# A change to a kernel

A Trainium2 kernel in raw Bass. Each change is traced through the code before it is run; then its result is given, and at the end why.

## The inputs

From the reference program:

~~~python
kernel_name = 'mk_macaron_d1_jaxref_r8_867f2d'
_drawn_inputs = setup_inputs
def setup_inputs(seed: int=0):
    np.random.seed(seed)
    _w = jnp.asarray
    def _L0_attn_setup():
        import jax, jax.numpy as jnp
        import numpy as np
        B, L, D = (2, 256, 128)
        H, HD = (16, 64)
        LD = 32
        key = jax.random.key(seed)
        ks = jax.random.split(key, 6)
        s = lambda fan_in: 1.0 / np.sqrt(fan_in)
        x_bld = jax.random.normal(ks[0], (B, L, D), dtype=jnp.float32)
        Wq = jax.random.normal(ks[1], (D, H, HD), dtype=jnp.float32) * s(D)
        Wkv_down = jax.random.normal(ks[2], (D, LD), dtype=jnp.float32) * s(D)
        Wk_up = jax.random.normal(ks[3], (LD, H, HD), dtype=jnp.float32) * s(LD)
        Wv_up = jax.random.normal(ks[4], (LD, H, HD), dtype=jnp.float32) * s(LD)
        Wout = jax.random.normal(ks[5], (H, HD, D), dtype=jnp.float32) * s(H * HD)
        return {'x_bld': x_bld, 'Wq': Wq, 'Wkv_down': Wkv_down, 'Wk_up': Wk_up, 'Wv_up': Wv_up, 'Wout': Wout}
    _L0_attn_in = _L0_attn_setup()
    def _L0_ffn_setup():
        import jax, jax.numpy as jnp
        import numpy as np
        INT4_QMAX = 7.0
        def simulate_quantize_int4(w):
            scale = jnp.max(jnp.abs(w)) / INT4_QMAX
            q = jnp.clip(jnp.round(w / scale), -8.0, 7.0)
            return q * scale
        key = jax.random.key(seed)
        k_x, k_w, k_bias, k_a, k_b = jax.random.split(key, 5)
        d_in, features, rank = (128, 128, 16)
        x = jax.random.normal(k_x, (4, 1024, d_in), dtype=jnp.float32)
        kernel = jax.random.normal(k_w, (d_in, features), dtype=jnp.float32)
        bias = jax.random.normal(k_bias, (features,), dtype=jnp.float32)
        a = jax.random.normal(k_a, (d_in, rank), dtype=jnp.float32) * (1.0 / np.sqrt(d_in))
        b = jax.random.normal(k_b, (rank, features), dtype=jnp.float32) * 0.01
        return {'x': x, 'kernel': kernel, 'bias': bias, 'a': a, 'b': b}
    _L0_ffn_in = _L0_ffn_setup()
    _d = {'L0_attn_x_bld': _L0_attn_in['x_bld'], 'L0_attn_Wq': _L0_attn_in['Wq'], 'L0_attn_Wkv_down': _L0_attn_in['Wkv_down'], 'L0_attn_Wk_up': _L0_attn_in['Wk_up'], 'L0_attn_Wv_up': _L0_attn_in['Wv_up'], 'L0_attn_Wout': _L0_attn_in['Wout'], 'L0_ffn_kernel': _L0_ffn_in['kernel'], 'L0_ffn_bias': _L0_ffn_in['bias'], 'L0_ffn_a': _L0_ffn_in['a'], 'L0_ffn_b': _L0_ffn_in['b']}
    _x0 = _d['L0_attn_x_bld']
    _d['L0_attn_x_bld'] = jax.random.normal(jax.random.fold_in(jax.random.key(seed), 1), (16, 512, 128), dtype=_x0.dtype)
    del _x0
    return _d
def setup_inputs(seed=0):
    import zlib
    import numpy as np
    out = dict(_drawn_inputs(seed))
    spreads = {}
    factors = {'L0_ffn_a': 8.0, 'L0_ffn_b': 8.0}
    for name, (base, spread) in spreads.items():
        noise = np.random.default_rng([zlib.crc32(name.encode()), seed]).standard_normal(out[name].shape)
        drawn = base * np.exp(spread * noise) if base else spread * noise
        out[name] = jnp.asarray(drawn.astype(out[name].dtype))
    for name, factor in factors.items():
        out[name] = (out[name] * factor).astype(out[name].dtype)
    return out
~~~

## The kernel

This version passes the check below. Parts that the changes do not touch are left out, as marked.

~~~python
from contextlib import ExitStack
import concourse.bass as bass
from concourse import mybir
F32 = mybir.dt.float32
F32R = mybir.dt.float32r
ALU = mybir.AluOpType
ACT = mybir.ActivationFunctionType
AX = mybir.AxisListType
P = 128
B, L, D = 16, 512, 128
H, HD, LD = 16, 64, 32
RANK = 16
TT = L // P
HG = P // LD
G = H // HG
EPS = 1e-5
QMAX = 7.0
MASKED = -3.0e38
ROUND = 1.5 * 2.0 ** 23
KS = 3 * LD
KM = KS + 1
F_UNITS = 9
HALF = H // 2
RING = 3
MAX_TILES = HALF * TT
A_DELAY = 6
A_ORDER = ([(0, i) for i in range(MAX_TILES)] + [(1, i) for i in range(A_DELAY)] + [(0, None)]
           + [(1, i) for i in range(A_DELAY, MAX_TILES)] + [(1, None)])
A_UNITS = len(A_ORDER)
A_TURNS = A_UNITS // RING
MAX_T = [A_ORDER.index((half, None)) for half in range(2)]
T_UNITS = 3
STEPS = G * TT
SCORES = STEPS * HG
DMA = 16
Q_DMAS = 3 * HG
def wait_batch(eng, sem, t, off, per, k):
    if isinstance(t, int):
        if t * per + off * per + k > 0:
            eng.wait_ge(sem, t * per + off * per + k)
    else:
        eng.wait_ge(sem, t * per + (off * per + k))
def nth(par):
    return DMA // 2, DMA - DMA // 2 * par
def units_of(s):
    first, n = 2, STEPS - 2
    return [] if s < first else list(range((s - first) * (A_UNITS - 1) // n, (s - first + 1) * (A_UNITS - 1) // n))
FRONT_AT = {1: 0, 2: 1, 4: 2, 5: 3, 6: 4, 7: 5, 8: 6, 9: 7, 10: 8}
TAIL_AT = {3: 0, 5: 1, 6: 2}
def macaron_block(nc, x, wq, wkv_down, wk_up, wv_up, wout, ffn_w, ffn_bias, ffn_a, ffn_b, out):
    ctx = ExitStack()
    with ctx:
        def sb(name, shape, dt=F32):
            return ctx.enter_context(nc.sbuf_tensor(name, shape, dt))
        def sem(name):
            return ctx.enter_context(nc.semaphore(name))
# ... lines 57 to 84 left out
        x1_back = sb("x1_back", [P, TT, D])
        x2 = sb("x2", [P, TT, D])
        x2b = sb("x2b", [P, TT, D])
        x3 = sb("x3", [P, TT, D])
# ... lines 89 to 92 left out
        t_stats = sb("t_stats", [P, TT, 6])
        t_mv = sb("t_mv", [P, TT, 2])
        t_var = sb("t_var", [P, TT])
        t_rstd = sb("t_rstd", [P, TT])
        xn = sb("xn", [P, TT, D])
        xn_t = sb("xn_t", [P, L])
        xn3 = sb("xn3", [P, TT, D])
        xn3_t = sb("xn3_t", [P, L])
        q_high = sb("q_high", [P, G, L], F32R)
        q_low = sb("q_low", [P, G, L], F32R)
        lat_staged = sb("lat_staged", [P, TT, LD])
# ... lines 104 to 106 left out
        lat = [sb(f"lat{i}", [P, TT, LD]) for i in range(2)]
        maxima = sb("maxima", [P, H * TT])
        max_t = [sb(f"max_t{i}", [HALF * TT, P], F32R) for i in range(2)]
        probs = [sb(f"probs{i}", [P, HG, L]) for i in range(2)]
        den = sb("den", [P, L])
        den_inv = sb("den_inv", [P, L])
        den_spread = sb("den_spread", [P, G, L])
        y_sb = sb("y_sb", [P, G, L])
        banks = [ctx.enter_context(nc.psum_tensor(f"bank{i}", [P, L], F32)) for i in range(8)]
        ring, (aux, score0, score1, y_bank, den_bank) = banks[:RING], banks[RING:]
        scores = [score0, score1]
        w_loaded = sem("w_loaded")
# ... lines 119 to 129 left out
        f_full = sem("f_full")
        f_free = sem("f_free")
        qh_made = sem("qh_made")
        kh_made = sem("kh_made")
        x1_saved = [sem("x1_saved0"), sem("x1_saved1")]
        x1_loaded = sem("x1_loaded")
        q_stacked = [sem("q_stacked0"), sem("q_stacked1")]
        keys_landed = sem("keys_landed")
        lat_landed = sem("lat_landed")
# ... lines 139 to 142 left out
        exp_done = sem("exp_done")
        p_ready = sem("p_ready")
        pv_done = sem("pv_done")
        y_free = sem("y_free")
        den_free = sem("den_free")
        den_made = sem("den_made")
        y_normed = sem("y_normed")
        t_dve = sem("t_dve")
        t_moments = sem("t_moments")
        t_pool = sem("t_pool")
        t_rstd_made = sem("t_rstd_made")
        x2b_made = sem("x2b_made")
        t_normed = sem("t_normed")
        t_full = sem("t_full")
        t_free = sem("t_free")
        out_stored = sem("out_stored")
        waits_passed = sem("waits_passed")
        def wait_batch_alone(eng, sem, t, off, per, k):
            wait_batch(eng, sem, t, off, per, k)
            eng.sem_inc(waits_passed, 1)
        def stages(t):
            known = isinstance(t, int)
            return [not known or 0 <= t + off < B for off in (0, 1, 2, -1)]
        LOOP_FROM, LOOP_TO = 2, B - 4
        def rounds(eng, one_round):
            for t in range(-2, LOOP_FROM):
                one_round(t, t % 2)
            with eng.Fori(LOOP_FROM, LOOP_TO, 2) as t:
                one_round(t, 0)
                one_round(t + 1, 1)
            for t in range(LOOP_TO, B + 1):
                one_round(t, t % 2)
        block = ctx.enter_context(nc.Block())
        @block.sync
        def _(sp):
# ... lines 178 to 188 left out
            def one_round(t, par):
                attend, top, prep, end = stages(t)
                def place_max(half):
                    wait_batch_alone(sp, a_free[MAX_T[half] % RING], t, 1 - half, A_TURNS, MAX_T[half] // RING + 1)
                    dst = q_stack[(1 + half + par) % 2][KS:KM, half * HALF:(half + 1) * HALF, :]
                    sp.dma_start(dst.rearrange("o h (i q) -> o (h i) q", q=P).bitcast(F32),
                                 max_t[half][:].bitcast(F32)).then_inc(max_landed[half], DMA)
                if attend:
                    place_max(1)
                if end:
                    wait_batch_alone(sp, x1_saved[1 - par], t, -1, *nth(1 - par))
                    wait_batch_alone(sp, t_free, t, -2, T_UNITS, 1)
                    sp.dma_start(x1_back[:], out_tiles[t - 1]).then_inc(x1_loaded, DMA)
                if not isinstance(t, int) or t + 3 < B:
                    wait_batch_alone(sp, f_normed, t, 1, 2, 1)
                    wait_batch_alone(sp, xb_made, t, 1, 1, 1)
                    sp.dma_start(x_in[:, 1 - par], x_tiles[t + 3]).then_inc(x_loaded[1 - par], DMA)
# ... lines 206 to 224 left out
                if prep:
                    wait_batch_alone(sp, f_free, t, 2, F_UNITS, 8)
                    wait_batch_alone(sp, s_full, t, 0, SCORES, SCORES)
                    sp.dma_start(keys[par][0:KS, :].bitcast(F32), keys_staged[:].bitcast(F32)).then_inc(keys_landed, DMA)
                    stack_queries(1)
                    wait_batch_alone(sp, f_free, t, 2, F_UNITS, 9)
                    wait_batch_alone(sp, pv_done, t, 0, STEPS, STEPS)
                    sp.dma_start(lat[par][:], lat_staged[:]).then_inc(lat_landed, DMA)
            rounds(sp, one_round)
            sp.wait_ge(out_stored, DMA * B)
            for saved in x1_saved:
                sp.wait_ge(saved, DMA * B // 2)
        @block.gpsimd
        def _(pool):
# ... lines 239 to 252 left out
            def one_round(t, par):
                attend, top, prep, end = stages(t)
                def rstd(moments, per, k, off, mv, var, out_, chain, done):
                    wait_batch_alone(pool, moments, t, off, per, k)
                    nc.gpsimd.tensor_scalar(var, mv, EPS, None, ALU.add).then_inc(chain, 1)
                    wait_batch(pool, chain, t, off, per, k)
                    nc.gpsimd.tensor_tensor(out_, var, neg_half[:], ALU.pow).then_inc(done, 1)
                for s in range(STEPS):
                    if prep and s == 0:
                        wait_batch(pool, x_loaded[par], t, 2, *nth(par))
                        wait_batch(pool, f_free, t, 1, F_UNITS, 2)
                        nc.gpsimd.tensor_tensor(xb[:], x_in[:, par], half_bias[:, None, :].broadcast_to([P, TT, D]),
                                                ALU.add).then_inc(xb_made, 1)
                        rstd(f_moments, 2, 1, 2, f_mv[:, 0, :, 1], f_var[:, 0], f_rstd[:, 0], f_pool, f_rstd_made)
                    if attend:
                        n = min(P, L)
                        wait_batch_alone(pool, exp_done, t, 0, SCORES, HG * (s + 1))
                        diag = probs[s % 2][:, :, 0:n]
                        nc.gpsimd.affine_select(out=diag, in_=diag, compare_op=ALU.is_ge, fill=0.0, base=0,
                                                pattern=[[0, HG], [1, n]], channel_multiplier=-1).then_inc(p_ready, 1)
                    if end and s == 3:
                        rstd(t_moments, 1, 1, -1, t_mv[:, :, 1], t_var[:], t_rstd[:], t_pool, t_rstd_made)
                    if prep and s == 2:
                        rstd(f_moments, 2, 2, 2, f_mv[:, 1, :, 1], f_var[:, 1], f_rstd[:, 1], f_pool, f_rstd_made)
                    if end and s == 4:
                        wait_batch(pool, t_free, t, -1, T_UNITS, 1)
                        nc.gpsimd.tensor_tensor(x2b[:], x2[:], half_bias[:, None, :].broadcast_to([P, TT, D]),
                                                ALU.add).then_inc(x2b_made, 1)
            rounds(pool, one_round)
        @block.scalar
        def _(act):
            def one_round(t, par):
                attend, top, prep, end = stages(t)
                def read_max(half):
                    v = MAX_T[half]
                    wait_batch(act, a_full, t, 1 - half, A_UNITS, v + 1)
                    wait_batch(act, max_landed[half], t, 1 - half, DMA, 0)
                    nc.scalar.activation(max_t[half][:], ring[v % RING][0:MAX_TILES, 0:P], ACT.Copy,
                                         scale=-1.0).then_inc(a_free[v % RING], 1)
                def exp(s, e):
                    n = L - P * (s % TT)
                    u = HG * s + e
                    wait_batch(act, s_full, t, 0, SCORES, u + 1)
                    if e == 0:
                        wait_batch(act, pv_done, t, 0, STEPS, s - 1)
                    nc.scalar.activation(probs[s % 2][:, e, 0:n], scores[u % 2][:, 0:n], ACT.Exp).then_inc(exp_done, 1)
                def read_y(g):
                    wait_batch(act, pv_done, t, 0, STEPS, TT * (g + 1))
                    if g == 0:
                        wait_batch(act, t_full, t, -1, T_UNITS, 1)
                    nc.scalar.activation(y_sb[:, g, :], y_bank[:], ACT.Copy).then_inc(y_free, 1)
                if attend:
                    read_max(1)
                for s in range(STEPS):
                    if attend:
                        exp(s, 0)
                        exp(s, 1)
                    if top and MAX_T[0] in units_of(s):
                        read_max(0)
                    if attend:
                        exp(s, 2)
                        exp(s, 3)
                        if s and s % TT == 0:
                            read_y(s // TT - 1)
                    if end and s == 5:
                        wait_batch(act, t_full, t, -1, T_UNITS, 2)
                        nc.scalar.activation(xn3_t[:], aux[:], ACT.Copy).then_inc(t_free, 1)
                    if prep:
                        if s in (1, 4):
                            wait_batch(act, f_full, t, 2, F_UNITS, 1 if s == 1 else 3)
                            nc.scalar.activation(xn_t[:], aux[:], ACT.Copy).then_inc(f_free, 1)
                        if 5 <= s < 5 + G:
                            g = s - 5
                            wait_batch(act, f_full, t, 2, F_UNITS, 4 + g)
                            wait_batch(act, q_stacked[g // 2], t, 2, Q_DMAS * DMA, 0)
                            nc.scalar.activation(q_high[:, g, :], aux[:], ACT.Copy).then_inc(qh_made, 1)
                        if s == 9:
                            wait_batch(act, f_full, t, 2, F_UNITS, 8)
                            wait_batch(act, keys_landed, t, 2, DMA, 0)
                            nc.scalar.activation(keys_staged[:], aux[0:KS, :], ACT.Copy).then_inc(kh_made, 1)
                        if s == 10:
                            wait_batch(act, f_full, t, 2, F_UNITS, 9)
                            wait_batch(act, lat_landed, t, 2, DMA, 0)
                            nc.scalar.activation(lat_staged[:].rearrange("p i c -> p (i c)"), aux[:, 0:TT * LD],
                                                 ACT.Copy).then_inc(f_free, 1)
                if attend:
                    read_y(G - 1)
                    nc.scalar.activation(den[:], den_bank[:], ACT.Copy).then_inc(den_free, 1)
            rounds(act, one_round)
        @block.tensor
        def _(pe):
            pe.wait_ge(w_loaded, 11 * DMA)
            pe.wait_ge(const_made, 9 + G)
            for j in range(H // 2):
                nc.tensor.transpose(ring[j // 4][:, (j % 4) * P:(j % 4 + 1) * P], wq_in[:, j * P:(j + 1) * P], identity[:])
# ... lines 348 to 365 left out
            def one_round(t, par):
                attend, top, prep, end = stages(t)
                def score(s, e):
                    g, j = divmod(s, TT)
                    u = HG * s + e
                    if e == 0 and j == 0 and g % 2 == 0:
                        wait_batch(pe, max_landed[g // 2], t, 0, DMA, DMA)
                    wait_batch(pe, exp_done, t, 0, SCORES, u - 1)
                    nc.tensor.matmul(scores[u % 2][:, 0:L - P * j], keys[par][:, j * P:(j + 1) * P],
                                     q_stack[par][:, g * HG + e, j * P:L], start=True, stop=True).then_inc(s_full, 1)
                def weigh_latents(s):
                    g, j = divmod(s, TT)
                    wait_batch(pe, p_ready, t, 0, STEPS, s + 1)
                    if s == 0:
                        wait_batch(pe, lat_landed, t, 0, DMA, DMA)
                    if j == 0:
                        wait_batch(pe, y_free, t, 0, G, g)
                    for e in range(HG):
                        nc.tensor.matmul(y_bank[e * LD:(e + 1) * LD, j * P:L], lat[par][:, j, :],
                                         probs[s % 2][:, e, 0:L - P * j], start=(j == 0), stop=(j == TT - 1))
                def weigh_ones(s):
                    g, j = divmod(s, TT)
                    if s == 0:
                        wait_batch(pe, den_free, t, 0, 1, 0)
                    for e in range(HG):
                        last = nc.tensor.matmul(den_bank[e * LD:(e + 1) * LD, j * P:L], group_ones[:, g, :],
                                                probs[s % 2][:, e, 0:L - P * j], start=(s == 0), stop=(s == STEPS - 1))
                    last.then_inc(pv_done, 1)
                def max_unit(v):
                    half, i = A_ORDER[v]
                    off, bank = 1, ring[v % RING]
                    if v == MAX_T[1]:
                        off = 0
                    wait_batch(pe, a_free[v % RING], t, off, A_TURNS, v // RING)
                    if i is None:
                        for w in (v - 1, v - 2):
                            wait_batch(pe, a_free[w % RING], t, off, A_TURNS, w // RING + 1)
                        nc.tensor.transpose(bank[0:MAX_TILES, 0:P], maxima[:, half * MAX_TILES:(half + 1) * MAX_TILES],
                                            identity[:]).then_inc(a_full, 1)
                        return
                    if i == 0:
                        wait_batch(pe, q_stacked[half], t, 1, Q_DMAS * DMA, Q_DMAS * DMA)
                        if half == 0:
                            wait_batch(pe, keys_landed, t, 1, DMA, DMA)
                    h, j = half * HALF + i // TT, i % TT
                    nc.tensor.matmul(bank[:, 0:P * (j + 1)], q_stack[1 - par][0:KS, h, j * P:(j + 1) * P],
                                     keys[1 - par][0:KS, 0:P * (j + 1)], start=True, stop=True).then_inc(a_full, 1)
                def front_unit(u):
                    wait_batch(pe, f_free, t, 2, F_UNITS, u)
                    if end and u in (2, 3, 4):
                        wait_batch(pe, t_free, t, -1, T_UNITS, u - 1)
                    if u in (0, 2):
                        wait_batch(pe, f_normed, t, 2, 2, 1 + u // 2)
                        for i in range(TT):
                            last = nc.tensor.transpose(aux[:, i * P:(i + 1) * P], xn[:, i, :], identity[:])
                    elif u == 1:
                        for i in range(TT):
                            last = nc.tensor.matmul(aux[:, i * D:(i + 1) * D], xn_t[:, i * P:(i + 1) * P], w_ffn[:],
                                                    start=True, stop=True)
                    elif u < 7:
                        w = w_query[:, 2 * (u - 3):2 * (u - 2)].rearrange("p j e c -> p (j e c)")
                        last = nc.tensor.matmul(aux[:], w, xn_t[:], start=True, stop=True)
                    elif u == 7:
                        last = nc.tensor.matmul(aux[0:KS, :], wkv3[:].rearrange("p r c -> p (r c)"), xn_t[:],
                                                start=True, stop=True)
                    else:
                        for i in range(TT):
                            last = nc.tensor.matmul(aux[:, i * LD:(i + 1) * LD], xn_t[:, i * P:(i + 1) * P],
                                                    wkv3[:, 0, :], start=True, stop=True)
                    last.then_inc(f_full, 1)
                def tail_unit(u):
                    wait_batch(pe, t_free, t, -1, T_UNITS, u)
                    if prep:
                        wait_batch(pe, f_free, t, 2, F_UNITS, u + 2)
                    elif u == 0:
                        pe.wait_ge(f_free, F_UNITS * B)
                    if u == 0:
                        wait_batch(pe, y_normed, t, -1, 1, 1)
                        for i in range(TT):
                            for g in range(G):
                                last = nc.tensor.matmul(aux[:, i * D:(i + 1) * D], y_sb[:, g, i * P:(i + 1) * P],
                                                        w_out[:, g, :], start=(g == 0), stop=(g == G - 1))
                    elif u == 1:
                        wait_batch(pe, t_normed, t, -1, 1, 1)
                        for i in range(TT):
                            last = nc.tensor.transpose(aux[:, i * P:(i + 1) * P], xn3[:, i, :], identity[:])
                    else:
                        for i in range(TT):
                            last = nc.tensor.matmul(aux[:, i * D:(i + 1) * D], xn3_t[:, i * P:(i + 1) * P], w_ffn[:],
                                                    start=True, stop=True)
                    last.then_inc(t_full, 1)
                if attend:
                    max_unit(MAX_T[1])
                for s in range(STEPS):
                    tiles = units_of(s) if top else []
                    if attend:
                        score(s, 0)
                        score(s, 1)
                    for v in tiles[:2]:
                        max_unit(v)
                    if attend:
                        score(s, 2)
                        if s:
                            weigh_latents(s - 1)
                    for v in tiles[2:4]:
                        max_unit(v)
                    if attend:
                        score(s, 3)
                        if s:
                            weigh_ones(s - 1)
                    for v in tiles[4:]:
                        max_unit(v)
                    if end and s in TAIL_AT:
                        tail_unit(TAIL_AT[s])
                    if prep and s in FRONT_AT:
                        front_unit(FRONT_AT[s])
                if attend:
                    weigh_latents(STEPS - 1)
                    weigh_ones(STEPS - 1)
            rounds(pe, one_round)
        @block.vector
        def _(dve):
            nc.vector.memset(keys[0][KS:KM, :].bitcast(F32), 1.0).then_inc(const_made, 1)
            nc.vector.memset(keys[1][KS:KM, :].bitcast(F32), 1.0).then_inc(const_made, 1)
            dve.wait_ge(w_loaded, 11 * DMA)
            nc.vector.tensor_scalar(half_bias[:], half_bias[:], 0.5, None, ALU.mult).then_inc(w_dve, 1)
# ... lines 492 to 500 left out
            def link(ins):
                chain[0] += 1
                ins.then_inc(w_chain, 1)
                dve.wait_ge(w_chain, chain[0])
# ... lines 505 to 521 left out
            def one_round(t, par):
                attend, top, prep, end = stages(t)
                def moments(src, stats, mv, chain, per, k, off, done):
                    for i in range(TT):
                        last = nc.vector.bn_stats(stats[:, i, :], src[:, i, :])
                    last.then_inc(chain, 1)
                    wait_batch_alone(dve, chain, t, off, per, k)
                    for i in range(TT):
                        last = nc.vector.bn_aggr(mv[:, i, :], stats[:, i, :])
                    last.then_inc(done, 1)
                def normalise(dst, src, mv, rstd):
                    for i in range(TT):
                        last = nc.vector.tensor_scalar(dst[:, i, :], src[:, i, :], mv[:, i, 0:1], rstd[:, i:i + 1],
                                                       ALU.subtract, ALU.mult)
                    return last
                def max_unit(v):
                    half, i = A_ORDER[v]
                    if i is None:
                        return
                    h, j = half * HALF + i // TT, i % TT
                    n = P * (j + 1)
                    wait_batch_alone(dve, a_full, t, 1, A_UNITS, v + 1)
                    bank = ring[v % RING][:, 0:n]
                    nc.vector.tensor_tensor_reduce(out=bank, in0=bank, in1=corner[:, L - n:],
                                                   scale=1.0, scalar=MASKED, op0=ALU.add, op1=ALU.max,
                                                   accum_out=maxima[:, h * TT + j:h * TT + j + 1]).then_inc(a_free[v % RING], 1)
                def normalise_y():
                    wait_batch(dve, den_free, t, -1, 1, 1)
                    nc.vector.reciprocal(den_inv[:], den[:]).then_inc(den_made, 1)
                    wait_batch_alone(dve, den_made, t, -1, 2, 1)
                    for g in range(G):
                        last = nc.vector.stream_shuffle(den_spread[:, g, :], den_inv[:], [g] * LD)
                    last.then_inc(den_made, 1)
                    wait_batch(dve, den_made, t, -1, 2, 2)
                    nc.vector.tensor_tensor(y_sb[:], y_sb[:], den_spread[:], ALU.mult).then_inc(y_normed, 1)
                for s in range(STEPS):
                    if top:
                        for v in units_of(s):
                            max_unit(v)
                    if end and s == 0:
                        normalise_y()
                    if end and s == 3:
                        wait_batch(dve, t_full, t, -1, T_UNITS, 1)
                        wait_batch(dve, x1_loaded, t, -1, DMA, DMA)
                        nc.vector.tensor_tensor(x2[:].rearrange("p i d -> p (i d)"), aux[:],
                                                x1_back[:].rearrange("p i d -> p (i d)"), ALU.add).then_inc(t_free, 1)
                        wait_batch(dve, t_free, t, -1, T_UNITS, 1)
                        moments(x2, t_stats, t_mv, t_dve, 1, 1, -1, t_moments)
                    if end and s == 5:
                        wait_batch(dve, t_rstd_made, t, -1, 1, 1)
                        normalise(xn3, x2, t_mv, t_rstd).then_inc(t_normed, 1)
                    if end and s == 6:
                        wait_batch(dve, t_full, t, -1, T_UNITS, 3)
                        wait_batch(dve, x2b_made, t, -1, 1, 1)
                        wait_batch(dve, out_stored, t, -1, DMA, 0)
                        nc.vector.tensor_tensor(x3[:].rearrange("p i d -> p (i d)"), aux[:],
                                                x2b[:].rearrange("p i d -> p (i d)"), ALU.add).then_inc(t_free, 1)
                    if prep:
                        if s == 0:
                            wait_batch(dve, x_loaded[par], t, 2, *nth(par))
                            moments(x_in[:, par], f_stats[:, 0], f_mv[:, 0], f_dve, 2, 1, 2, f_moments)
                        if s == 1:
                            wait_batch(dve, f_rstd_made, t, 2, 2, 1)
                            wait_batch(dve, f_full, t, 1, F_UNITS, 3)
                            normalise(xn, x_in[:, par], f_mv[:, 0], f_rstd[:, 0]).then_inc(f_normed, 1)
                        if s == 2:
                            wait_batch(dve, f_full, t, 2, F_UNITS, 2)
                            wait_batch(dve, xb_made, t, 2, 1, 1)
                            wait_batch(dve, x1_saved[par], t, 0, *nth(par))
                            nc.vector.tensor_tensor(x1[:, par].rearrange("p i d -> p (i d)"), aux[:],
                                                    xb[:].rearrange("p i d -> p (i d)"), ALU.add).then_inc(f_free, 1)
                            wait_batch(dve, f_free, t, 2, F_UNITS, 2)
                            moments(x1[:, par], f_stats[:, 1], f_mv[:, 1], f_dve, 2, 2, 2, f_moments)
                        if s == 4:
                            wait_batch(dve, f_rstd_made, t, 2, 2, 2)
                            normalise(xn, x1[:, par], f_mv[:, 1], f_rstd[:, 1]).then_inc(f_normed, 1)
                        if 5 <= s < 5 + G:
                            g = s - 5
                            wait_batch(dve, qh_made, t, 2, G, g + 1)
                            nc.vector.tensor_tensor(q_low[:, g, :], aux[:], q_high[:, g, :].bitcast(F32),
                                                    ALU.subtract).then_inc(f_free, 1)
                        if s == 9:
                            wait_batch(dve, kh_made, t, 2, 1, 1)
                            low = keys_staged[LD:2 * LD, :]
                            nc.vector.tensor_tensor(low, aux[LD:2 * LD, :], low.bitcast(F32),
                                                    ALU.subtract).then_inc(f_free, 1)
            rounds(dve, one_round)
_INS = ['L0_attn_x_bld', 'L0_attn_Wq', 'L0_attn_Wkv_down', 'L0_attn_Wk_up', 'L0_attn_Wv_up', 'L0_attn_Wout',
        'L0_ffn_kernel', 'L0_ffn_bias', 'L0_ffn_a', 'L0_ffn_b']
_OUTS = [((16, 512, 128), 'float32')]
def kernel(**inputs):
# ... lines 613 to 618 left out
    for name in _INS:
        a = _np.ascontiguousarray(inputs[name])
        arrays[f"in_{name}_dram"] = a
        args.append(nc.dram_tensor(f"in_{name}_dram", a.shape, _mybir.dt.from_np(a.dtype), kind="ExternalInput").ap())
    for i, (shape, dtype) in enumerate(_OUTS):
        dt = _mybir.dt.from_np(_np.dtype(dtype))
        args.append(nc.dram_tensor(f"out_{i}_dram", shape, dt, kind="ExternalOutput").ap())
# ... lines 626 to 630 left out
~~~

## The check

Each version is built for the chip and then run in the instruction-level simulator with its race detector on. The run must end, and the outputs must be finite and agree with the reference within bounds. A version can fail by a data race, a semaphore race, a deadlock, NaN or inf, wrong values, a read of memory that it has not written, or a refusal by the build. The simulator fills memory that was never written with NaN and refuses most reads of bytes that still belong to an earlier tile.

## Change 1, to the kernel above

~~~diff
--- before.py
+++ after.py
@@ -45,8 +45,10 @@
 def units_of(s):
     first, n = 2, STEPS - 2
     return [] if s < first else list(range((s - first) * (A_UNITS - 1) // n, (s - first + 1) * (A_UNITS - 1) // n))
-FRONT_AT = {1: 0, 2: 1, 4: 2, 5: 3, 6: 4, 7: 5, 8: 6, 9: 7, 10: 8}
-TAIL_AT = {3: 0, 5: 1, 6: 2}
+FRONT_AT = [2, 3, 6, 7, 8, 9, 10, 11, 12]
+TAIL_AT = [6, 9, 10]
+LAG = 2
+BUFS = 4
 def macaron_block(nc, x, wq, wkv_down, wk_up, wv_up, wout, ffn_w, ffn_bias, ffn_a, ffn_b, out):
     ctx = ExitStack()
     with ctx:
@@ -107,7 +109,7 @@
         lat = [sb(f"lat{i}", [P, TT, LD]) for i in range(2)]
         maxima = sb("maxima", [P, H * TT])
         max_t = [sb(f"max_t{i}", [HALF * TT, P], F32R) for i in range(2)]
-        probs = [sb(f"probs{i}", [P, HG, L]) for i in range(2)]
+        probs = [sb(f"probs{i}", [P, HG, L]) for i in range(BUFS)]
         den = sb("den", [P, L])
         den_inv = sb("den_inv", [P, L])
         den_spread = sb("den_spread", [P, G, L])
@@ -195,6 +197,10 @@
                                  max_t[half][:].bitcast(F32)).then_inc(max_landed[half], DMA)
                 if attend:
                     place_max(1)
+                if top:
+                    wait_batch_alone(sp, f_free, t, 1, F_UNITS, 9)
+                    wait_batch_alone(sp, pv_done, t, -1, STEPS, STEPS)
+                    sp.dma_start(lat[1 - par][:], lat_staged[:]).then_inc(lat_landed, DMA)
                 if end:
                     wait_batch_alone(sp, x1_saved[1 - par], t, -1, *nth(1 - par))
                     wait_batch_alone(sp, t_free, t, -2, T_UNITS, 1)
@@ -227,9 +233,6 @@
                     wait_batch_alone(sp, s_full, t, 0, SCORES, SCORES)
                     sp.dma_start(keys[par][0:KS, :].bitcast(F32), keys_staged[:].bitcast(F32)).then_inc(keys_landed, DMA)
                     stack_queries(1)
-                    wait_batch_alone(sp, f_free, t, 2, F_UNITS, 9)
-                    wait_batch_alone(sp, pv_done, t, 0, STEPS, STEPS)
-                    sp.dma_start(lat[par][:], lat_staged[:]).then_inc(lat_landed, DMA)
             rounds(sp, one_round)
             sp.wait_ge(out_stored, DMA * B)
             for saved in x1_saved:
@@ -267,14 +270,14 @@
                     if attend:
                         n = min(P, L)
                         wait_batch_alone(pool, exp_done, t, 0, SCORES, HG * (s + 1))
-                        diag = probs[s % 2][:, :, 0:n]
+                        diag = probs[s % BUFS][:, :, 0:n]
                         nc.gpsimd.affine_select(out=diag, in_=diag, compare_op=ALU.is_ge, fill=0.0, base=0,
                                                 pattern=[[0, HG], [1, n]], channel_multiplier=-1).then_inc(p_ready, 1)
-                    if end and s == 3:
+                    if end and s == 7:
                         rstd(t_moments, 1, 1, -1, t_mv[:, :, 1], t_var[:], t_rstd[:], t_pool, t_rstd_made)
-                    if prep and s == 2:
+                    if prep and s == 4:
                         rstd(f_moments, 2, 2, 2, f_mv[:, 1, :, 1], f_var[:, 1], f_rstd[:, 1], f_pool, f_rstd_made)
-                    if end and s == 4:
+                    if end and s == 8:
                         wait_batch(pool, t_free, t, -1, T_UNITS, 1)
                         nc.gpsimd.tensor_tensor(x2b[:], x2[:], half_bias[:, None, :].broadcast_to([P, TT, D]),
                                                 ALU.add).then_inc(x2b_made, 1)
@@ -294,50 +297,48 @@
                     u = HG * s + e
                     wait_batch(act, s_full, t, 0, SCORES, u + 1)
                     if e == 0:
-                        wait_batch(act, pv_done, t, 0, STEPS, s - 1)
-                    nc.scalar.activation(probs[s % 2][:, e, 0:n], scores[u % 2][:, 0:n], ACT.Exp).then_inc(exp_done, 1)
-                def read_y(g):
-                    wait_batch(act, pv_done, t, 0, STEPS, TT * (g + 1))
+                        wait_batch(act, pv_done, t, 0, STEPS, s - BUFS + 1)
+                    nc.scalar.activation(probs[s % BUFS][:, e, 0:n], scores[u % 2][:, 0:n], ACT.Exp).then_inc(exp_done, 1)
+                def read_y(off, g):
+                    wait_batch(act, pv_done, t, off, STEPS, TT * (g + 1))
                     if g == 0:
-                        wait_batch(act, t_full, t, -1, T_UNITS, 1)
+                        wait_batch(act, t_full, t, off - 1, T_UNITS, 1)
                     nc.scalar.activation(y_sb[:, g, :], y_bank[:], ACT.Copy).then_inc(y_free, 1)
-                if attend:
-                    read_max(1)
                 for s in range(STEPS):
                     if attend:
                         exp(s, 0)
+                    if s == LAG and end:
+                        read_y(-1, G - 1)
+                        nc.scalar.activation(den[:], den_bank[:], ACT.Copy).then_inc(den_free, 1)
+                    if s > LAG and (s - LAG) % TT == 0 and attend:
+                        read_y(0, (s - LAG) // TT - 1)
+                    if s == 1 and attend:
+                        read_max(1)
+                    if top and s and MAX_T[0] in units_of(s - 1):
+                        read_max(0)
+                    if attend:
                         exp(s, 1)
-                    if top and MAX_T[0] in units_of(s):
-                        read_max(0)
-                    if attend:
-                        exp(s, 2)
-                        exp(s, 3)
-                        if s and s % TT == 0:
-                            read_y(s // TT - 1)
-                    if end and s == 5:
+                    if end and s - 1 == TAIL_AT[1]:
                         wait_batch(act, t_full, t, -1, T_UNITS, 2)
                         nc.scalar.activation(xn3_t[:], aux[:], ACT.Copy).then_inc(t_free, 1)
-                    if prep:
-                        if s in (1, 4):
-                            wait_batch(act, f_full, t, 2, F_UNITS, 1 if s == 1 else 3)
+                    if prep and s - 1 in FRONT_AT:
+                        u = FRONT_AT.index(s - 1)
+                        wait_batch(act, f_full, t, 2, F_UNITS, u + 1)
+                        if u in (0, 2):
                             nc.scalar.activation(xn_t[:], aux[:], ACT.Copy).then_inc(f_free, 1)
-                        if 5 <= s < 5 + G:
-                            g = s - 5
-                            wait_batch(act, f_full, t, 2, F_UNITS, 4 + g)
-                            wait_batch(act, q_stacked[g // 2], t, 2, Q_DMAS * DMA, 0)
-                            nc.scalar.activation(q_high[:, g, :], aux[:], ACT.Copy).then_inc(qh_made, 1)
-                        if s == 9:
-                            wait_batch(act, f_full, t, 2, F_UNITS, 8)
+                        elif 3 <= u < 3 + G:
+                            wait_batch(act, q_stacked[(u - 3) // 2], t, 2, Q_DMAS * DMA, 0)
+                            nc.scalar.activation(q_high[:, u - 3, :], aux[:], ACT.Copy).then_inc(qh_made, 1)
+                        elif u == 3 + G:
                             wait_batch(act, keys_landed, t, 2, DMA, 0)
                             nc.scalar.activation(keys_staged[:], aux[0:KS, :], ACT.Copy).then_inc(kh_made, 1)
-                        if s == 10:
-                            wait_batch(act, f_full, t, 2, F_UNITS, 9)
+                        elif u == 4 + G:
                             wait_batch(act, lat_landed, t, 2, DMA, 0)
                             nc.scalar.activation(lat_staged[:].rearrange("p i c -> p (i c)"), aux[:, 0:TT * LD],
                                                  ACT.Copy).then_inc(f_free, 1)
-                if attend:
-                    read_y(G - 1)
-                    nc.scalar.activation(den[:], den_bank[:], ACT.Copy).then_inc(den_free, 1)
+                    if attend:
+                        exp(s, 2)
+                        exp(s, 3)
             rounds(act, one_round)
         @block.tensor
         def _(pe):
@@ -373,23 +374,23 @@
                     wait_batch(pe, exp_done, t, 0, SCORES, u - 1)
                     nc.tensor.matmul(scores[u % 2][:, 0:L - P * j], keys[par][:, j * P:(j + 1) * P],
                                      q_stack[par][:, g * HG + e, j * P:L], start=True, stop=True).then_inc(s_full, 1)
-                def weigh_latents(s):
+                def weigh_latents(off, s):
                     g, j = divmod(s, TT)
-                    wait_batch(pe, p_ready, t, 0, STEPS, s + 1)
+                    wait_batch(pe, p_ready, t, off, STEPS, s + 1)
                     if s == 0:
-                        wait_batch(pe, lat_landed, t, 0, DMA, DMA)
+                        wait_batch(pe, lat_landed, t, off, DMA, DMA)
                     if j == 0:
-                        wait_batch(pe, y_free, t, 0, G, g)
+                        wait_batch(pe, y_free, t, off, G, g)
                     for e in range(HG):
-                        nc.tensor.matmul(y_bank[e * LD:(e + 1) * LD, j * P:L], lat[par][:, j, :],
-                                         probs[s % 2][:, e, 0:L - P * j], start=(j == 0), stop=(j == TT - 1))
-                def weigh_ones(s):
+                        nc.tensor.matmul(y_bank[e * LD:(e + 1) * LD, j * P:L], lat[(par + off) % 2][:, j, :],
+                                         probs[s % BUFS][:, e, 0:L - P * j], start=(j == 0), stop=(j == TT - 1))
+                def weigh_ones(off, s):
                     g, j = divmod(s, TT)
                     if s == 0:
-                        wait_batch(pe, den_free, t, 0, 1, 0)
+                        wait_batch(pe, den_free, t, off, 1, 0)
                     for e in range(HG):
                         last = nc.tensor.matmul(den_bank[e * LD:(e + 1) * LD, j * P:L], group_ones[:, g, :],
-                                                probs[s % 2][:, e, 0:L - P * j], start=(s == 0), stop=(s == STEPS - 1))
+                                                probs[s % BUFS][:, e, 0:L - P * j], start=(s == 0), stop=(s == STEPS - 1))
                     last.then_inc(pv_done, 1)
                 def max_unit(v):
                     half, i = A_ORDER[v]
@@ -412,8 +413,9 @@
                                      keys[1 - par][0:KS, 0:P * (j + 1)], start=True, stop=True).then_inc(a_full, 1)
                 def front_unit(u):
                     wait_batch(pe, f_free, t, 2, F_UNITS, u)
-                    if end and u in (2, 3, 4):
-                        wait_batch(pe, t_free, t, -1, T_UNITS, u - 1)
+                    turns = sum(s <= FRONT_AT[u] for s in TAIL_AT)
+                    if end:
+                        wait_batch(pe, t_free, t, -1, T_UNITS, turns)
                     if u in (0, 2):
                         wait_batch(pe, f_normed, t, 2, 2, 1 + u // 2)
                         for i in range(TT):
@@ -436,11 +438,12 @@
                 def tail_unit(u):
                     wait_batch(pe, t_free, t, -1, T_UNITS, u)
                     if prep:
-                        wait_batch(pe, f_free, t, 2, F_UNITS, u + 2)
+                        turns = sum(s < TAIL_AT[u] for s in FRONT_AT)
+                        wait_batch(pe, f_free, t, 2, F_UNITS, turns)
                     elif u == 0:
                         pe.wait_ge(f_free, F_UNITS * B)
                     if u == 0:
-                        wait_batch(pe, y_normed, t, -1, 1, 1)
+                        wait_batch(pe, y_normed, t, -1, G, G)
                         for i in range(TT):
                             for g in range(G):
                                 last = nc.tensor.matmul(aux[:, i * D:(i + 1) * D], y_sb[:, g, i * P:(i + 1) * P],
@@ -454,34 +457,36 @@
                             last = nc.tensor.matmul(aux[:, i * D:(i + 1) * D], xn3_t[:, i * P:(i + 1) * P], w_ffn[:],
                                                     start=True, stop=True)
                     last.then_inc(t_full, 1)
-                if attend:
-                    max_unit(MAX_T[1])
                 for s in range(STEPS):
                     tiles = units_of(s) if top else []
+                    off, back = (0, s - LAG) if s >= LAG else (-1, s - LAG + STEPS)
+                    weigh = attend if s >= LAG else end
                     if attend:
                         score(s, 0)
+                    for v in tiles[:1]:
+                        max_unit(v)
+                    if attend:
                         score(s, 1)
-                    for v in tiles[:2]:
+                    if weigh:
+                        weigh_latents(off, back)
+                    for v in tiles[1:2]:
                         max_unit(v)
                     if attend:
                         score(s, 2)
-                        if s:
-                            weigh_latents(s - 1)
                     for v in tiles[2:4]:
                         max_unit(v)
+                    if weigh:
+                        weigh_ones(off, back)
                     if attend:
                         score(s, 3)
-                        if s:
-                            weigh_ones(s - 1)
+                        if s == 0:
+                            max_unit(MAX_T[1])
                     for v in tiles[4:]:
                         max_unit(v)
                     if end and s in TAIL_AT:
-                        tail_unit(TAIL_AT[s])
+                        tail_unit(TAIL_AT.index(s))
                     if prep and s in FRONT_AT:
-                        front_unit(FRONT_AT[s])
-                if attend:
-                    weigh_latents(STEPS - 1)
-                    weigh_ones(STEPS - 1)
+                        front_unit(FRONT_AT.index(s))
             rounds(pe, one_round)
         @block.vector
         def _(dve):
@@ -545,37 +550,58 @@
                     nc.vector.tensor_tensor_reduce(out=bank, in0=bank, in1=corner[:, L - n:],
                                                    scale=1.0, scalar=MASKED, op0=ALU.add, op1=ALU.max,
                                                    accum_out=maxima[:, h * TT + j:h * TT + j + 1]).then_inc(a_free[v % RING], 1)
-                def normalise_y():
-                    wait_batch(dve, den_free, t, -1, 1, 1)
-                    nc.vector.reciprocal(den_inv[:], den[:]).then_inc(den_made, 1)
-                    wait_batch_alone(dve, den_made, t, -1, 2, 1)
-                    for g in range(G):
-                        last = nc.vector.stream_shuffle(den_spread[:, g, :], den_inv[:], [g] * LD)
-                    last.then_inc(den_made, 1)
-                    wait_batch(dve, den_made, t, -1, 2, 2)
-                    nc.vector.tensor_tensor(y_sb[:], y_sb[:], den_spread[:], ALU.mult).then_inc(y_normed, 1)
+                def invert(k):
+                    if k == 0:
+                        wait_batch(dve, den_free, t, -1, 1, 1)
+                    part = slice(k * L // 2, (k + 1) * L // 2)
+                    nc.vector.reciprocal(den_inv[:, part], den[:, part]).then_inc(den_made, 1)
+                def spread(g):
+                    if g == 0:
+                        wait_batch_alone(dve, den_made, t, -1, 2 + G, 2)
+                    nc.vector.stream_shuffle(den_spread[:, g, :], den_inv[:], [g] * LD).then_inc(den_made, 1)
+                def scale_y(g):
+                    wait_batch(dve, den_made, t, -1, 2 + G, 3 + g)
+                    if g == 0:
+                        wait_batch(dve, y_free, t, -1, G, G)
+                    nc.vector.tensor_tensor(y_sb[:, g, :], y_sb[:, g, :], den_spread[:, g, :],
+                                            ALU.mult).then_inc(y_normed, 1)
                 for s in range(STEPS):
-                    if top:
-                        for v in units_of(s):
-                            max_unit(v)
-                    if end and s == 0:
-                        normalise_y()
-                    if end and s == 3:
-                        wait_batch(dve, t_full, t, -1, T_UNITS, 1)
-                        wait_batch(dve, x1_loaded, t, -1, DMA, DMA)
-                        nc.vector.tensor_tensor(x2[:].rearrange("p i d -> p (i d)"), aux[:],
-                                                x1_back[:].rearrange("p i d -> p (i d)"), ALU.add).then_inc(t_free, 1)
-                        wait_batch(dve, t_free, t, -1, T_UNITS, 1)
-                        moments(x2, t_stats, t_mv, t_dve, 1, 1, -1, t_moments)
-                    if end and s == 5:
-                        wait_batch(dve, t_rstd_made, t, -1, 1, 1)
-                        normalise(xn3, x2, t_mv, t_rstd).then_inc(t_normed, 1)
-                    if end and s == 6:
-                        wait_batch(dve, t_full, t, -1, T_UNITS, 3)
-                        wait_batch(dve, x2b_made, t, -1, 1, 1)
-                        wait_batch(dve, out_stored, t, -1, DMA, 0)
-                        nc.vector.tensor_tensor(x3[:].rearrange("p i d -> p (i d)"), aux[:],
-                                                x2b[:].rearrange("p i d -> p (i d)"), ALU.add).then_inc(t_free, 1)
+                    tiles = units_of(s) if top else []
+                    for v in tiles[:2]:
+                        max_unit(v)
+                    if end:
+                        if s in (LAG, LAG + 1):
+                            invert(s - LAG)
+                        elif s == LAG + 2:
+                            spread(0)
+                            spread(1)
+                        elif s == LAG + 3:
+                            scale_y(0)
+                            scale_y(1)
+                        elif s == TAIL_AT[0] + 1:
+                            wait_batch(dve, t_full, t, -1, T_UNITS, 1)
+                            wait_batch(dve, x1_loaded, t, -1, DMA, DMA)
+                            nc.vector.tensor_tensor(x2[:].rearrange("p i d -> p (i d)"), aux[:],
+                                                    x1_back[:].rearrange("p i d -> p (i d)"), ALU.add).then_inc(t_free, 1)
+                            wait_batch(dve, t_free, t, -1, T_UNITS, 1)
+                            moments(x2, t_stats, t_mv, t_dve, 1, 1, -1, t_moments)
+                        elif s == TAIL_AT[1]:
+                            wait_batch(dve, t_rstd_made, t, -1, 1, 1)
+                            normalise(xn3, x2, t_mv, t_rstd).then_inc(t_normed, 1)
+                        elif s == TAIL_AT[2] + 1:
+                            wait_batch(dve, t_full, t, -1, T_UNITS, 3)
+                            wait_batch(dve, x2b_made, t, -1, 1, 1)
+                            wait_batch(dve, out_stored, t, -1, DMA, 0)
+                            nc.vector.tensor_tensor(x3[:].rearrange("p i d -> p (i d)"), aux[:],
+                                                    x2b[:].rearrange("p i d -> p (i d)"), ALU.add).then_inc(t_free, 1)
+                    for v in tiles[2:4]:
+                        max_unit(v)
+                    if end and s == LAG + 2:
+                        spread(2)
+                        spread(3)
+                    if end and s == LAG + 3:
+                        scale_y(2)
+                        scale_y(3)
                     if prep:
                         if s == 0:
                             wait_batch(dve, x_loaded[par], t, 2, *nth(par))
@@ -584,7 +610,7 @@
                             wait_batch(dve, f_rstd_made, t, 2, 2, 1)
                             wait_batch(dve, f_full, t, 1, F_UNITS, 3)
                             normalise(xn, x_in[:, par], f_mv[:, 0], f_rstd[:, 0]).then_inc(f_normed, 1)
-                        if s == 2:
+                        if s == FRONT_AT[1] + 1:
                             wait_batch(dve, f_full, t, 2, F_UNITS, 2)
                             wait_batch(dve, xb_made, t, 2, 1, 1)
                             wait_batch(dve, x1_saved[par], t, 0, *nth(par))
@@ -592,19 +618,21 @@
                                                     xb[:].rearrange("p i d -> p (i d)"), ALU.add).then_inc(f_free, 1)
                             wait_batch(dve, f_free, t, 2, F_UNITS, 2)
                             moments(x1[:, par], f_stats[:, 1], f_mv[:, 1], f_dve, 2, 2, 2, f_moments)
-                        if s == 4:
+                        if s == FRONT_AT[2]:
                             wait_batch(dve, f_rstd_made, t, 2, 2, 2)
                             normalise(xn, x1[:, par], f_mv[:, 1], f_rstd[:, 1]).then_inc(f_normed, 1)
-                        if 5 <= s < 5 + G:
-                            g = s - 5
+                        if s - 1 in FRONT_AT[3:3 + G]:
+                            g = FRONT_AT.index(s - 1) - 3
                             wait_batch(dve, qh_made, t, 2, G, g + 1)
                             nc.vector.tensor_tensor(q_low[:, g, :], aux[:], q_high[:, g, :].bitcast(F32),
                                                     ALU.subtract).then_inc(f_free, 1)
-                        if s == 9:
+                        if s == FRONT_AT[3 + G] + 1:
                             wait_batch(dve, kh_made, t, 2, 1, 1)
                             low = keys_staged[LD:2 * LD, :]
                             nc.vector.tensor_tensor(low, aux[LD:2 * LD, :], low.bitcast(F32),
                                                     ALU.subtract).then_inc(f_free, 1)
+                    for v in tiles[4:]:
+                        max_unit(v)
             rounds(dve, one_round)
 _INS = ['L0_attn_x_bld', 'L0_attn_Wq', 'L0_attn_Wkv_down', 'L0_attn_Wk_up', 'L0_attn_Wv_up', 'L0_attn_Wout',
         'L0_ffn_kernel', 'L0_ffn_bias', 'L0_ffn_a', 'L0_ffn_b']
~~~

### Trace

1. Hunks in order.
 - `FRONT_AT = [2, 3, 6, 7, 8, 9, 10, 11, 12]` and `TAIL_AT = [6, 9, 10]` become lists; `LAG = 2`, `BUFS = 4`.
 - `probs` goes from two to four buffers of [P, 4, 512] fp32, 16 KiB more per partition.
 - SP: the `lat` DMA moves from the prep round to the start of the next round, under `top`.
 - Pool: `probs[s % BUFS]`; the rstd calls go to s 7 and 4, x2b to s 8.
 - ACT: `exp` waits `s - BUFS + 1`; `read_y(off, g)` runs LAG steps late; `exp(s, 1)` and later exps come after `read_y` in the step; aux reads come one step after their PE unit.
 - PE: weighing takes an offset and lags by 2; `max_unit(MAX_T[1])` moves to s 0; the aux turn counts are computed.
 - DVE: y normalisation is split into invert, spread and scale per group; max units are interleaved; aux reads are at unit step + 1.

2. Space and buffers. The full SBUF total cannot be formed, since lines 57 to 84 are partly left out. For the four buffers, `exp(s, 0)` overwrites the buffer of step s-4 and waits pv_done `t*16 + s - 3`, which is s-4 counted as finished. At s = 0 that is 16t - 3, meaning step 12 of the previous batch, which uses slot 0. The slots agree because 16 is a multiple of 4, and `wait_batch(act, pv_done, t, 0, STEPS, s - BUFS + 1)` closes this.

3. The moved `lat` copy. In round t it writes `lat[1 - par]`, read in round t+1 as `lat[par]`. Before overwriting it waits pv_done `t*16 - 16 + 16`, so batch t-1, which used that buffer, has finished. The last weighing of t-1 is `weigh_ones(-1, 15)` at PE s = 1, ahead of the first current use at s = 2, which concerns the other buffer, `lat[par]`. The source is ready at f_free `9t + 9 + 9`. The two waits in front of the DMA close this one.

4. Does `max_unit(MAX_T[1])` at PE s = 0 still serve its reader? A_UNITS is 32 + 6 + 1 + 26 + 1 = 66, so MAX_T is [38, 65]. `units_of(15)` ends before 65, so unit 65 remains for the next round. ACT reads it at s = 1 after `exp(1, 0)`; PE issues it after `score(0, 3)`, which needs exp_done 2 of that round, and neither exp lies behind the read. `score(8, 0)` then waits max_landed[1], well later. No cycle here.

5. Rounds without `end`. At t = 0, `end` is false (t - 1 = -1), so `front_unit` skips its t_free wait. Front 2 at PE s = 6 waits f_free 2 from DVE s = 4 and f_normed 2 from DVE s = 6, whose max tiles PE has already issued in that step. Front 5 at s = 9 waits f_free 5 from the q_low of DVE s = 9, behind ACT's q_high after `exp(9, 1)`. PE has issued all scores of s 9 by then. These advance.

6. `read_y(0, 0)` at t = 0. ACT at s = 6 satisfies `(s - LAG) % TT == 0` with g = (6 - 2)//4 - 1 = 0. It waits pv_done 4, reached at PE s = 5 by `weigh_ones(0, 3)`. Its second wait is `wait_batch(act, t_full, t, off - 1, T_UNITS, 1)`, value 0 - 3 + 1 = -2, so none. Round 0 gets through this point.

7. The same place at t = 1, where attend, top, prep and end are all true. ACT order at s = 6 is `exp(6, 0)`, `read_y(0, 0)`, and only then `exp(6, 1)`. The t_full wait has value 3 - 3 + 1 = 1. Who makes t_full 1? Only `last.then_inc(t_full, 1)` in `tail_unit`; round 0 ran none, so it is the `tail_unit(0)` of this round, at `TAIL_AT[0]` = 6, after all scores and weighings of that step on PE.

8. Can PE reach that `tail_unit(0)`? At s = 6 PE runs `score(6, 0)`, one max unit, `score(6, 1)`, then `weigh_latents(0, 4)`, since 6 >= LAG gives off 0 and back 4. With divmod(4, 4) = (1, 0), j is 0 and it waits `wait_batch(pe, y_free, t, off, G, g)`, value 4*1 + 1 = 5. Earlier y_free increments: batch 0 gave three reads in round 0 and its fourth at ACT s = 2 of round 1, 4 in total. The fifth is exactly the `read_y(0, 0)` of step 7. So PE waits for ACT's read, and ACT waits for PE's tail unit that comes later in PE's stream. Each engine's own instruction stream holds the wait, so nothing behind it is issued.

9. Is there another route around? Without the y_free wait, `score(6, 3)` has u = 27 and waits exp_done 26 within the batch, which includes `exp(6, 1)`, u = 25; ACT places that after `read_y(0, 0)`. That is a second closed chain through the same t_full wait.

10. The aux turns are also worth testing. At PE s = 6, `front_unit(2)` follows `tail_unit(0)`; turns counts TAIL_AT entries <= 6, so 1, and `wait_batch(pe, t_free, t, -1, T_UNITS, turns)` asks for 1 at t = 1. That comes from the x2 add at DVE s = 7, behind `tiles[:2]`. `units_of(7)` runs from 5*65//14 = 23 to 6*65//14 - 1 = 26, and `max_unit(23)` waits a_full 132 + 24 = 156. By the end of its s = 6 PE has issued units to 22, giving 155; unit 23 is issued at PE s = 7, behind front 2. This is an independent cycle. The like pair at s = 9 has front 5 waiting t_free 2 from ACT s = 10, behind `exp(10, 0)`, whose score PE has not issued.

11. Remaining places, briefly. `tail_unit(0)` needs y_normed G from DVE s = 5, and its y_free G wait is met by ACT s = 2. `den_made` counts 2 inverts and 4 spreads against per 2 + G, which agrees. `lat[(par + off) % 2]` selects the previous parity for off = -1. The split operations keep engine and memory kinds: reciprocal, shuffle and multiply act in SBUF on the same start partition. No unordered access emerges before round 1, s = 6.

12. Weighing. The first cycle met is ACT's `read_y(0, 0)` on t_full against PE's `weigh_latents(0, 4)` on y_free, in round t = 1 at s = 6. It depends on no timing, since both values are fixed by program order. The t_free cycles rank behind it. Space is the only earlier obstacle that cannot be fully summed. The forecast is that the run stops with PE and ACT waiting on each other, and the other engines behind them.

Verdict before the run: it deadlocks (chance of passing: 2 in 100).

### Result

The version deadlocked.

~~~text
DeadlockException: Deadlock detected!
simulate(): machine quiescent with 44 timeline(s) still parked — deadlock:
  core 0 I-1639: parked on SemWait { wait: SyncWait { sync_type: semaphore, id: 144, ant_name: Some("t_full"), wait_mode: sem_ge_imm, wait_value: Some(1), wait_reg: None }, receive_overhead_ns: 8 }
  core 0 I-229: parked on SemWait { wait: SyncWait { sync_type: semaphore, id: 145, ant_name: Some("t_free"), wait_mode: sem_ge_imm, wait_value: Some(3), wait_reg: None }, receive_overhead_ns: 0 }
  core 0 I-4093: parked on SemWait { wait: SyncWait { sync_type: semaphore, id: 134, ant_name: Some("y_free"), wait_mode: sem_ge_imm, wait_value: Some(5), wait_reg: None }, receive_overhead_ns: 29 }
[cut]
~~~

## Trying a fix

Steps 7 and 8 found it: `t_full` 1 is ACT's wait, `y_free` 5 is PE's, in round 1; `t_free` 3 is likely SP's, on a left-out line; the rest is cut. Step 10's shared-step cycles need mending too, so every tail unit needs its own step, the first before 6.

~~~diff
--- before.py
+++ after.py
@@ -47,5 +47,5 @@
     return [] if s < first else list(range((s - first) * (A_UNITS - 1) // n, (s - first + 1) * (A_UNITS - 1) // n))
 FRONT_AT = [2, 3, 6, 7, 8, 9, 10, 11, 12]
-TAIL_AT = [6, 9, 10]
+TAIL_AT = [5, 13, 14]
 LAG = 2
 BUFS = 4
~~~

DVE scales `y_sb` at step 5, so `tail_unit(0)` can run there and `t_full` reaches 1 before ACT's step 6. Front units keep 6 to 12; tails 1 and 2 take 13 and 14, with the last `aux` read at DVE step 15. The computed turns become 2, 9, 9 for the tails and 1 from front 2 onward. All `elif` steps stay distinct. The left-out SP store now waits until step 15; its place among the copies is the main risk. Chance of passing: 88 in 100.

The patched version passed the check.

The run confirms that one schedule line ends the deadlock in the simulator; the patched version was not run on a chip. It cures the reported fault, since `tail_unit(0)` at step 5 comes before both the `read_y(0, 0)` that waits for it and the `weigh_latents(0, 4)` that waits for that read. It also removes step 10's cycles, since no tail unit shares a step with a front unit. It gives up the change's placing of tails 1 and 2 among the front units, moving them from steps 9 and 10 to 13 and 14. That the `t_free` wait and the late store are SP's was guessed from left-out lines.

## Why change 1 failed

The rule comes from the code: a wait holds everything later in that engine's stream, so the instruction that meets it must not stand behind something the waiting engine has yet to supply. In the passing kernel `tail_unit(0)` stood at step 3, ahead of `read_y(0)` at step 4 and `weigh_latents(4)` at step 5. The change put it at the end of step 6, behind the `weigh_latents(0, 4)` of that step; this is the cycle that the messages report.

The cycles of step 10 have a second source. In the passing kernel `TAIL_AT` and `FRONT_AT` did share steps 5 and 6. That was safe because ACT and DVE freed `aux` within the same step, behind nothing that PE had still to issue. The change put those reads one step later, and with that a shared step became a cycle. A chip would hang as well, since the cycle follows from program order (not run).

The trace in hindsight. The forecast was right. Steps 7 and 8 decided it, and step 9's chain and step 10's cycles recount correctly: 23 = 5*65//14, a_full 132 + 23 = 155 against 156. The message does not show step 10's waits, because PE stops earlier, and no run tested them alone; the patched version removes them together with the first cycle. Step 2 left the space total open because of left-out lines; the result settles it, since the version built and ran.

To carry over. When a per-step schedule moves a producer or a consumer of a shared buffer, write out each engine's order in the step where the buffer is next overwritten. Check that the instruction that meets the overwriting engine's wait does not itself need, and does not stand behind a wait that needs, anything that the overwriting engine issues only after its own wait.
